# Gram stage repacked to 27 columns per member with one 108x108 product per group, evacuation moved from the Vector engine to the Scalar engine, single gram buffer, new pick schedule

A Trainium2 kernel in raw Bass, reviewed for correctness before it was run.

## The reference

~~~python
import numpy as np
import jax
import jax.numpy as jnp
def _softmax(x, axis=-1):
    return jax.nn.softmax(x, axis=axis)
def _gelu(x):
    return jax.nn.gelu(x, approximate=True)
def _silu(x):
    return jax.nn.silu(x)
def _sigmoid(x):
    return jax.nn.sigmoid(x)
def _layernorm(x, axis=-1, eps=1e-05):
    m = jnp.mean(x, axis=axis, keepdims=True)
    v = jnp.var(x, axis=axis, keepdims=True)
    return (x - m) / jnp.sqrt(v + eps)
def _scatter_add(tgt, idx, src, axis=0):
    return tgt.at[idx].add(src)
def _segment_sum(src, seg, n):
    return jax.ops.segment_sum(src, seg, n)
kernel_name = 'mk_dlrm_tower_d1_rec_r8_109305'
def setup_inputs(seed: int=0):
    np.random.seed(seed)
    _w = jnp.asarray
    def _rec_inputs():
        import jax
        import jax.numpy as jnp
        _tk = jax.random.key(seed)
        ids = jnp.stack([jax.random.randint(jax.random.fold_in(_tk, 200 + f), (2048,), 0, v, jnp.int32) for f, v in enumerate([1250, 1250, 12500, 12500, 12500, 12500, 1250, 1250, 1000, 1000, 1000, 125000, 1250, 1000, 1250, 1250, 12500, 12500, 1250, 1000, 12500, 1000, 12500, 1250, 1250, 1250])], axis=1)
        tbl_0 = 0.05 * jax.random.normal(jax.random.fold_in(_tk, 500 + 0), (1250, 128), jnp.float32)
        tbl_1 = 0.05 * jax.random.normal(jax.random.fold_in(_tk, 500 + 1), (1250, 128), jnp.float32)
        tbl_2 = 0.05 * jax.random.normal(jax.random.fold_in(_tk, 500 + 2), (12500, 128), jnp.float32)
        tbl_3 = 0.05 * jax.random.normal(jax.random.fold_in(_tk, 500 + 3), (12500, 128), jnp.float32)
        tbl_4 = 0.05 * jax.random.normal(jax.random.fold_in(_tk, 500 + 4), (12500, 128), jnp.float32)
        tbl_5 = 0.05 * jax.random.normal(jax.random.fold_in(_tk, 500 + 5), (12500, 128), jnp.float32)
        tbl_6 = 0.05 * jax.random.normal(jax.random.fold_in(_tk, 500 + 6), (1250, 128), jnp.float32)
        tbl_7 = 0.05 * jax.random.normal(jax.random.fold_in(_tk, 500 + 7), (1250, 128), jnp.float32)
        tbl_8 = 0.05 * jax.random.normal(jax.random.fold_in(_tk, 500 + 8), (1000, 128), jnp.float32)
        tbl_9 = 0.05 * jax.random.normal(jax.random.fold_in(_tk, 500 + 9), (1000, 128), jnp.float32)
        tbl_10 = 0.05 * jax.random.normal(jax.random.fold_in(_tk, 500 + 10), (1000, 128), jnp.float32)
        tbl_11 = 0.05 * jax.random.normal(jax.random.fold_in(_tk, 500 + 11), (125000, 128), jnp.float32)
        tbl_12 = 0.05 * jax.random.normal(jax.random.fold_in(_tk, 500 + 12), (1250, 128), jnp.float32)
        tbl_13 = 0.05 * jax.random.normal(jax.random.fold_in(_tk, 500 + 13), (1000, 128), jnp.float32)
        tbl_14 = 0.05 * jax.random.normal(jax.random.fold_in(_tk, 500 + 14), (1250, 128), jnp.float32)
        tbl_15 = 0.05 * jax.random.normal(jax.random.fold_in(_tk, 500 + 15), (1250, 128), jnp.float32)
        tbl_16 = 0.05 * jax.random.normal(jax.random.fold_in(_tk, 500 + 16), (12500, 128), jnp.float32)
        tbl_17 = 0.05 * jax.random.normal(jax.random.fold_in(_tk, 500 + 17), (12500, 128), jnp.float32)
        tbl_18 = 0.05 * jax.random.normal(jax.random.fold_in(_tk, 500 + 18), (1250, 128), jnp.float32)
        tbl_19 = 0.05 * jax.random.normal(jax.random.fold_in(_tk, 500 + 19), (1000, 128), jnp.float32)
        tbl_20 = 0.05 * jax.random.normal(jax.random.fold_in(_tk, 500 + 20), (12500, 128), jnp.float32)
        tbl_21 = 0.05 * jax.random.normal(jax.random.fold_in(_tk, 500 + 21), (1000, 128), jnp.float32)
        tbl_22 = 0.05 * jax.random.normal(jax.random.fold_in(_tk, 500 + 22), (12500, 128), jnp.float32)
        tbl_23 = 0.05 * jax.random.normal(jax.random.fold_in(_tk, 500 + 23), (1250, 128), jnp.float32)
        tbl_24 = 0.05 * jax.random.normal(jax.random.fold_in(_tk, 500 + 24), (1250, 128), jnp.float32)
        tbl_25 = 0.05 * jax.random.normal(jax.random.fold_in(_tk, 500 + 25), (1250, 128), jnp.float32)
        _rk = jax.random.fold_in(_tk, 7)
        r_dense_features = -0.000520686 + 1.00062 * jax.random.normal(jax.random.fold_in(_rk, 101), (2048, 128), jnp.float32)
        W_top1 = 0.0405887 * jax.random.normal(jax.random.fold_in(_tk, 801), (607, 512), jnp.float32)
        W_top2 = 0.0441942 * jax.random.normal(jax.random.fold_in(_tk, 802), (512, 256), jnp.float32)
        W_top3 = 0.0625 * jax.random.normal(jax.random.fold_in(_tk, 803), (256, 1), jnp.float32)
        b_top1 = jnp.zeros((512,), jnp.float32)
        b_top2 = jnp.zeros((256,), jnp.float32)
        return (r_dense_features, ids, tbl_0, tbl_1, tbl_2, tbl_3, tbl_4, tbl_5, tbl_6, tbl_7, tbl_8, tbl_9, tbl_10, tbl_11, tbl_12, tbl_13, tbl_14, tbl_15, tbl_16, tbl_17, tbl_18, tbl_19, tbl_20, tbl_21, tbl_22, tbl_23, tbl_24, tbl_25, W_top1, b_top1, W_top2, b_top2, W_top3)
    r_dense_features, ids, tbl_0, tbl_1, tbl_2, tbl_3, tbl_4, tbl_5, tbl_6, tbl_7, tbl_8, tbl_9, tbl_10, tbl_11, tbl_12, tbl_13, tbl_14, tbl_15, tbl_16, tbl_17, tbl_18, tbl_19, tbl_20, tbl_21, tbl_22, tbl_23, tbl_24, tbl_25, W_top1, b_top1, W_top2, b_top2, W_top3 = _rec_inputs()
    def _L0_rec_setup():
        import jax, jax.numpy as jnp
        import numpy as np
        F = 26
        B, D = (2048, 128)
        _IU0, _IU1 = np.triu_indices(F + 1, k=1)
        _IU0 = jnp.asarray(_IU0)
        _IU1 = jnp.asarray(_IU1)
        key = jax.random.key(seed)
        k1, k2 = jax.random.split(key)
        dense_features = jax.random.normal(k1, (B, D), dtype=jnp.float32)
        sparse_features = jax.random.normal(k2, (B, F, D), dtype=jnp.float32)
        return {'dense_features': dense_features, 'sparse_features': sparse_features}
    _L0_rec_all = _L0_rec_setup()
    _L0_rec_in = {k: v for k, v in _L0_rec_all.items() if k in ()}
    del _L0_rec_all
    return {'r_dense_features': r_dense_features, 'ids': ids, 'tbl_0': tbl_0, 'tbl_1': tbl_1, 'tbl_2': tbl_2, 'tbl_3': tbl_3, 'tbl_4': tbl_4, 'tbl_5': tbl_5, 'tbl_6': tbl_6, 'tbl_7': tbl_7, 'tbl_8': tbl_8, 'tbl_9': tbl_9, 'tbl_10': tbl_10, 'tbl_11': tbl_11, 'tbl_12': tbl_12, 'tbl_13': tbl_13, 'tbl_14': tbl_14, 'tbl_15': tbl_15, 'tbl_16': tbl_16, 'tbl_17': tbl_17, 'tbl_18': tbl_18, 'tbl_19': tbl_19, 'tbl_20': tbl_20, 'tbl_21': tbl_21, 'tbl_22': tbl_22, 'tbl_23': tbl_23, 'tbl_24': tbl_24, 'tbl_25': tbl_25, 'W_top1': W_top1, 'b_top1': b_top1, 'W_top2': W_top2, 'b_top2': b_top2, 'W_top3': W_top3}
def reference(r_dense_features, ids, tbl_0, tbl_1, tbl_2, tbl_3, tbl_4, tbl_5, tbl_6, tbl_7, tbl_8, tbl_9, tbl_10, tbl_11, tbl_12, tbl_13, tbl_14, tbl_15, tbl_16, tbl_17, tbl_18, tbl_19, tbl_20, tbl_21, tbl_22, tbl_23, tbl_24, tbl_25, W_top1, b_top1, W_top2, b_top2, W_top3):
    import jax
    import jax.numpy as jnp
    def _L0_rec_ref(dense_features, sparse_features):
        import jax, jax.numpy as jnp
        import numpy as np
        F = 26
        B, D = (2048, 128)
        _IU0, _IU1 = np.triu_indices(F + 1, k=1)
        _IU0 = jnp.asarray(_IU0)
        _IU1 = jnp.asarray(_IU1)
        combined = jnp.concatenate([dense_features[:, None, :], sparse_features], axis=1)
        interactions = jnp.einsum('bfd,bgd->bfg', combined, combined)
        interactions_flat = interactions[:, _IU0, _IU1]
        return jnp.concatenate([dense_features, interactions_flat], axis=1)
    e = jnp.stack([tbl_0[ids[:, 0]], tbl_1[ids[:, 1]], tbl_2[ids[:, 2]], tbl_3[ids[:, 3]], tbl_4[ids[:, 4]], tbl_5[ids[:, 5]], tbl_6[ids[:, 6]], tbl_7[ids[:, 7]], tbl_8[ids[:, 8]], tbl_9[ids[:, 9]], tbl_10[ids[:, 10]], tbl_11[ids[:, 11]], tbl_12[ids[:, 12]], tbl_13[ids[:, 13]], tbl_14[ids[:, 14]], tbl_15[ids[:, 15]], tbl_16[ids[:, 16]], tbl_17[ids[:, 17]], tbl_18[ids[:, 18]], tbl_19[ids[:, 19]], tbl_20[ids[:, 20]], tbl_21[ids[:, 21]], tbl_22[ids[:, 22]], tbl_23[ids[:, 23]], tbl_24[ids[:, 24]], tbl_25[ids[:, 25]]], axis=1)
    z = _L0_rec_ref(r_dense_features, e)
    z = z.reshape(z.shape[0], -1)
    h = jnp.concatenate([z, r_dense_features], axis=1)
    h = jnp.maximum(h @ W_top1 + b_top1, 0.0)
    h = jnp.maximum(h @ W_top2 + b_top2, 0.0)
    y = h @ W_top3
    return y
_drawn_inputs = setup_inputs
def setup_inputs(seed=0):
    import zlib
    import numpy as np
    out = dict(_drawn_inputs(seed))
    spreads = {'b_top1': (0.0, 0.1), 'b_top2': (0.0, 0.1)}
    factors = {}
    for name, (base, spread) in spreads.items():
        noise = np.random.default_rng([zlib.crc32(name.encode()), seed]).standard_normal(out[name].shape)
        drawn = base * np.exp(spread * noise) if base else spread * noise
        out[name] = jnp.asarray(drawn.astype(out[name].dtype))
    for name, factor in factors.items():
        out[name] = (out[name] * factor).astype(out[name].dtype)
    return out
~~~

## The kernel before

This version passed the check below.

~~~python
import numpy as np
import concourse.bass as bass
from concourse import mybir
from contextlib import ExitStack
F32 = mybir.dt.float32
F32R = mybir.dt.float32r
I32 = mybir.dt.int32
ACT = mybir.ActivationFunctionType
ALU = mybir.AluOpType
BATCH, DIM, TABLES = 2048, 128, 26
FEATURES = TABLES + 1
HID1, HID2 = 512, 256
PAIRS = FEATURES * (FEATURES - 1) // 2
P = 128
TILE, CHUNK_TILES, LAP_TILES = P, 2, 4
TILES = BATCH // TILE
CHUNK = TILE * CHUNK_TILES
CHUNKS = BATCH // CHUNK
LAPS = TILES // LAP_TILES
MEMBERS, GROUPS = 4, TILE // 4
SLOT = P // MEMBERS
CHUNK_GROUPS = GROUPS * CHUNK_TILES
GROUP_COLS = MEMBERS * FEATURES
BATCH_GROUPS = 4
GRAM_BATCHES = GROUPS // BATCH_GROUPS
PICKED = [8, 9, 10, 13, 19, 21]
PICKED_ROWS = 1000
GATHERED = [f for f in range(TABLES) if f not in PICKED]
PLACE = {f: 1 + n for n, f in enumerate(GATHERED + PICKED)}
UNIT = 4
UNITS = [GATHERED[n:n + UNIT] for n in range(0, len(GATHERED), UNIT)]
NU = len(UNITS)
PARTS = 8
PART_ROWS = PICKED_ROWS // PARTS
DUO = 2
DUOS = len(PICKED) // DUO
PICKS = DUOS * PARTS
RING = 8
AHEAD = 3
SHIFTS = (FEATURES - 1) // 2
PAIR_TILES = 3
PAIR_F = FEATURES // PAIR_TILES
PAIR_ROWS = SHIFTS * PAIR_F
WRAP_F = FEATURES - SHIFTS
H1_TILES, H2_TILES = HID1 // P, HID2 // P
ACCS = H1_TILES + H2_TILES + 1
LAST_K = [PAIR_TILES] * H1_TILES + [H1_TILES - 1] * H2_TILES + [H2_TILES - 1]
MLP_ITEMS = [(acc, k) for acc in range(ACCS) for k in range(LAST_K[acc] + 1)]
def share(items, steps, n):
    return items[len(items) * n // steps:len(items) * (n + 1) // steps] if 0 <= n < steps else []
def merge(*lists):
    keyed = [((n + 0.5) / len(x), i, v) for i, x in enumerate(lists) for n, v in enumerate(x)]
    return [v for _, _, v in sorted(keyed, key=lambda k: k[:2])]
def events(j, u):
    odd, half_picks, half_mlp = j % 2, PICKS // 2, len(MLP_ITEMS) // 2
    grams = [("gram", b) for b in share(list(range(GRAM_BATCHES)), NU, u)]
    if odd:
        picks = share(list(range(half_picks)), NU - 1, u - 1)
        mlp = share(MLP_ITEMS[:half_mlp], NU - 3, u - 3)
    else:
        picks = share(list(range(half_picks, PICKS)), NU, u)
        mlp = share(MLP_ITEMS[half_mlp:], NU - 1, u)
    start = [("start_picks", 0)] if odd and u == 1 else []
    return [("unit", u)] + start + merge(grams, [("pick", i) for i in picks], [("mlp", m) for m in mlp])
def steps(emit, lap, tiles):
    for j in tiles:
        for u in range(NU):
            for kind, which in events(j, u):
                known = isinstance(lap, int)
                t = LAP_TILES * lap + j if known else None
                if kind == "gram" and known and t < 1:
                    continue
                if kind == "mlp" and known and (t < 3 or t == TILES - 1):
                    continue
                if kind in ("start_picks", "pick") and known and t == TILES - 1:
                    continue
                emit(kind, which, lap, j)
def gram_tile(lap, j):
    return (lap, j - 1) if j else (lap - 1, LAP_TILES - 1)
def mlp_chunk(lap, j):
    return 2 * lap + {0: -2, 1: -1, 2: -1, 3: 0}[j], (0, 1, 1, 0)[j]
def pick_chunk(lap, j):
    return 2 * lap + (j + 1) // 2, (0, 1, 1, 0)[j]
def build(nc, ids, picked_ids, x_t, tables, w_pairs, w_dense_a, w_dense_b, b1, w2, b2, w3, eye, row_of, chooser, out):
    ids_t = ids.rearrange("(t p) f -> t p f", p=P)
    picked_ids_c = picked_ids.rearrange("n (c m) -> c n m", m=CHUNK)
    x_tiles = x_t.rearrange("d (t p) -> t d p", p=TILE)
    x_chunks = x_t.rearrange("d (c n) -> c d n", n=CHUNK)
    out_v = out.rearrange("(c j s q) o -> c o s j q", j=CHUNK_TILES, s=MEMBERS, q=GROUPS)
    scratch = nc.dram_tensor("gram_scratch", [2, FEATURES + SHIFTS, MEMBERS, FEATURES, CHUNK_GROUPS], F32).ap()
    with ExitStack() as ctx:
        def sb(name, shape, dt=F32):
            return ctx.enter_context(nc.sbuf_tensor(name, shape, dt))
        def pb(name):
            return ctx.enter_context(nc.psum_tensor(name, [P, 512], F32))
        def sem(name):
            return ctx.enter_context(nc.semaphore(name))
        index = sb("index", [P, LAP_TILES, TABLES], I32)
        rows = sb("rows", [P, 2, len(GATHERED), DIM])
        x_tile = sb("x_tile", [P, LAP_TILES, TILE])
        emb = sb("emb", [P, LAP_TILES, GROUPS, MEMBERS, SLOT])
        raw_tables = emb[0:PART_ROWS, 2:4].rearrange("p j q s f -> p (j q s f)")[
            :, 0:len(PICKED) * PARTS * DIM].rearrange("p (n r) -> p n r", n=len(PICKED))
        halves = sb("halves", [PART_ROWS, 2, len(PICKED), PARTS * DIM], F32R)
        row_sb = sb("row_sb", [PART_ROWS, PARTS])
        chooser_raw = sb("chooser_raw", [len(PICKED), len(PICKED), P])
        chooser_sb = sb("chooser_sb", [len(PICKED), len(PICKED), P], F32R)
        picked_raw = sb("picked_raw", [len(PICKED), 2, CHUNK], I32)
        picked = sb("picked", [len(PICKED), 2, CHUNK], F32R)
        one_hot = sb("one_hot", [PART_ROWS, RING, DUO * CHUNK], F32R)
        gram = sb("gram", [P, 2, FEATURES, CHUNK_GROUPS])
        pairs = sb("pairs", [PAIR_ROWS, PAIR_TILES, MEMBERS, CHUNK_GROUPS])
        x_mlp = sb("x_mlp", [P, CHUNK])
        wp_sb = sb("wp_sb", [PAIR_ROWS, PAIR_TILES, HID1])
        wx_sb = sb("wx_sb", [P, HID1])
        wxb_sb = sb("wxb_sb", [P, HID1])
        w2_sb = sb("w2_sb", [P, H1_TILES, HID2])
        w3_sb = sb("w3_sb", [P, H2_TILES])
        b1_sb = sb("b1_sb", [P, H1_TILES])
        b2_sb = sb("b2_sb", [P, H2_TILES])
        eye_sb = sb("eye_sb", [P, P])
        h1 = sb("h1", [P, H1_TILES, CHUNK])
        h2 = sb("h2", [P, H2_TILES, CHUNK])
        y_row = sb("y_row", [1, CHUNK])
        unit_ps = [pb(f"unit_ps{i}") for i in range(2)]
        gram_ps = [pb(f"gram_ps{i}") for i in range(2)]
        mlp_ps = [pb(f"mlp_ps{i}") for i in range(2)]
        ids_ps, duo_ps = pb("ids_ps"), pb("duo_ps")
        index_in = [sem(f"index_in{i}") for i in range(LAP_TILES)]
        x_in = [sem(f"x_in{i}") for i in range(LAP_TILES)]
        picked_in = [sem(f"picked_in{i}") for i in range(2)]
        gathered = [[sem(f"gathered{i}_{u}") for u in range(NU)] for i in range(2)]
        table_in = [sem(f"table_in{n}") for n in range(len(PICKED))]
        high_split, low_split = sem("high_split"), sem("low_split")
        weights_in, constants_in, eye_in = sem("weights_in"), sem("constants_in"), sem("eye_in")
        chooser_placed = sem("chooser_placed")
        dense_summed, spare_zeroed = sem("dense_summed"), sem("spare_zeroed")
        x_placed, picked_placed = sem("x_placed"), sem("picked_placed")
        unit_ready, unit_taken = sem("unit_ready"), sem("unit_taken")
        ids_ready, one_hot_ready, one_hot_used, duo_taken = (
            sem("ids_ready"), sem("one_hot_ready"), sem("one_hot_used"), sem("duo_taken"))
        gram_ready, gram_taken = sem("gram_ready"), sem("gram_taken")
        scratch_out = [sem(f"scratch_out{s}") for s in range(MEMBERS)]
        mlp_in, mlp_ready = sem("mlp_in"), sem("mlp_ready")
        h1_taken, h2_taken, y_taken, y_out = sem("h1_taken"), sem("h2_taken"), sem("y_taken"), sem("y_out")
        gram_left = sem("gram_left")
        units_opened, loads_opened = sem("units_opened"), sem("loads_opened")
        WEIGHT_DMAS, MLP_DMAS = 7, MEMBERS * PAIR_TILES + 1
        def emb_place(j, place, n):
            return emb[:, j, :, :, place:place + n].rearrange("d q s f -> d f s q")
        def number(lap, j):
            return LAP_TILES * lap + j
        def early(lap, j, tiles):
            return isinstance(lap, int) and number(lap, j) < tiles
        block = ctx.enter_context(nc.Block())
        @block.sync
        def _(sp):
            def load_tile(lap, j):
                t = number(lap, j)
                if not early(lap, j, LAP_TILES):
                    sp.wait_ge(unit_ready, NU * (t - LAP_TILES + 1))
                    sp.sem_inc(loads_opened, 1)
                sp.dma_start(index[:, j, :], ids_t[t]).then_inc(index_in[j], 16)
                if not early(lap, j, LAP_TILES):
                    sp.wait_ge(x_placed, t - LAP_TILES + 1)
                    sp.sem_inc(loads_opened, 1)
                sp.dma_start(x_tile[:, j, :], x_tiles[t]).then_inc(x_in[j], 16)
            def load_picked(c, i):
                if not (isinstance(c, int) and c < 2):
                    sp.wait_ge(picked_placed, c - 1)
                    sp.sem_inc(loads_opened, 1)
                sp.dma_start(picked_raw[:, i, :], picked_ids_c[c]).then_inc(picked_in[i], 16)
            def bounce(c, i):
                sp.wait_ge(gram_taken, GRAM_BATCHES * CHUNK_TILES * (c + 1))
                sp.sem_inc(loads_opened, 1)
                for s in range(MEMBERS):
                    r = SLOT * s
                    sp.dma_start(scratch[i, 0:FEATURES, s, :, :],
                                 gram[r:r + FEATURES, i]).then_inc(scratch_out[s], 16)
                    sp.dma_start(scratch[i, FEATURES:FEATURES + SHIFTS, s, WRAP_F:, :],
                                 gram[r:r + SHIFTS, i, WRAP_F:, :]).then_inc(scratch_out[s], 16)
                sp.wait_ge(h1_taken, H1_TILES * c + 1)
                sp.sem_inc(loads_opened, 1)
                sp.dma_start(x_mlp[:, :], x_chunks[c]).then_inc(mlp_in, 16)
                row = MEMBERS * FEATURES * CHUNK_GROUPS
                for s in range(MEMBERS):
                    sp.wait_ge(scratch_out[s], 32 * (c + 1))
                    if s == MEMBERS - 1:
                        sp.sem_inc(gram_left, 1)
                    for k in range(PAIR_TILES):
                        first = scratch[i, 1 + PAIR_F * k, s, PAIR_F * k, :]
                        src = bass.AP(tensor=first.tensor, offset=first.offset,
                                      ap=[[row, SHIFTS], [row + CHUNK_GROUPS, PAIR_F], [1, CHUNK_GROUPS]])
                        sp.dma_start(pairs[:, k, s], src).then_inc(mlp_in, 16)
                sp.wait_ge(mlp_in, 16 * MLP_DMAS * (c + 1))
                sp.sem_inc(loads_opened, 1)
            sp.sem_inc(gram_left, 1)
            load_tile(0, 0)
            load_picked(0, 0)
            sp.dma_start(row_sb[:, :], row_of).then_inc(constants_in, 16)
            for n, f in enumerate(PICKED):
                sp.dma_start(raw_tables[:, n, :], tables[f].rearrange("(p r) d -> p (r d)", r=PARTS)
                             ).then_inc(table_in[n], 16)
                if n == 0:
                    sp.dma_start(eye_sb[:, :], eye).then_inc(eye_in, 16)
                    load_tile(0, 1)
            load_tile(0, 2)
            load_picked(1, 1)
            load_tile(0, 3)
            with sp.Fori(1, LAPS) as lap:
                load_tile(lap, 0)
                load_tile(lap, 1)
                load_picked(2 * lap, 0)
                bounce(2 * lap - 2, 0)
                load_tile(lap, 2)
                load_tile(lap, 3)
                load_picked(2 * lap + 1, 1)
                bounce(2 * lap - 1, 1)
            bounce(CHUNKS - 2, 0)
            bounce(CHUNKS - 1, 1)
        @block.gpsimd
        def _(pool):
            def gather_tile(lap, j):
                i = j % 2
                pool.wait_ge(index_in[j], 16 * (lap + 1))
                pool.sem_inc(units_opened, 1)
                for u, unit in enumerate(UNITS):
                    if not early(lap, j, 2):
                        pool.wait_ge(unit_ready, NU * (number(lap, j) - 2) + u + 1)
                        pool.sem_inc(units_opened, 1)
                    for f in unit:
                        nc.gpsimd.indirect_dma_start(
                            out=rows[:, i, PLACE[f] - 1, :], out_offset=None, in_=tables[f],
                            in_offset=bass.IndirectOffsetOnAxis(ap=index[:, j, f:f + 1], axis=0),
                        ).then_inc(gathered[i][u], 16)
            for j in range(LAP_TILES):
                gather_tile(0, j)
            with pool.Fori(1, LAPS) as lap:
                for j in range(LAP_TILES):
                    gather_tile(lap, j)
        def mlp_operands(acc, k):
            if acc < H1_TILES:
                m = slice(acc * P, (acc + 1) * P)
                if k < PAIR_TILES:
                    return wp_sb[:, k, m], pairs[:, k, :, :]
                return wx_sb[:, m], x_mlp[:, :].rearrange("d (j s q) -> d s j q", j=CHUNK_TILES, s=MEMBERS)
            if acc < H1_TILES + H2_TILES:
                m = acc - H1_TILES
                return w2_sb[:, k, m * P:(m + 1) * P], h1[:, k, :]
            return w3_sb[:, k:k + 1], h2[:, k, :]
        @block.tensor
        def _(pe):
            def unit(lap, j, u):
                i, n = j % 2, NU * number(lap, j) + u
                pe.wait_ge(gathered[i][u], 16 * UNIT * (2 * lap + j // 2 + 1))
                if not (isinstance(lap, int) and n < 2):
                    pe.wait_ge(unit_taken, n - 1)
                for a, f in enumerate(UNITS[u]):
                    last = nc.tensor.transpose(unit_ps[(j + u) % 2][:, a * TILE:(a + 1) * TILE],
                                               rows[:, i, PLACE[f] - 1, :], eye_sb[:, :])
                last.then_inc(unit_ready, 1)
            def gram_batch(lap, j, b):
                if b == 0:
                    pe.wait_ge(unit_taken, NU * (number(lap, j) + 1))
                    pe.wait_ge(x_placed, number(lap, j) + 1)
                    pe.wait_ge(duo_taken, DUOS * (2 * lap + j // 2 + 1))
                n = GRAM_BATCHES * number(lap, j) + b
                if not (isinstance(lap, int) and n < 2):
                    pe.wait_ge(gram_taken, n - 1)
                for a in range(BATCH_GROUPS):
                    q = b * BATCH_GROUPS + a
                    last = nc.tensor.matmul(gram_ps[b % 2][:, a * GROUP_COLS:(a + 1) * GROUP_COLS],
                                            emb[:, j, q, :, :].rearrange("d s f -> d (s f)"),
                                            emb[:, j, q, :, 0:FEATURES], start=True, stop=True)
                last.then_inc(gram_ready, 1)
            def spread_ids(c, i, duo):
                if duo == 0:
                    pe.wait_ge(picked_placed, c + 1)
                if not (isinstance(c, int) and DUOS * c + duo == 0):
                    pe.wait_ge(one_hot_ready, PARTS * (DUOS * c + duo))
                for a in range(DUO):
                    last = nc.tensor.matmul(ids_ps[:, a * CHUNK:(a + 1) * CHUNK], chooser_sb[:, duo * DUO + a, :],
                                            picked[:, i, :], start=True, stop=True)
                last.then_inc(ids_ready, 1)
            def pick(c, i, n):
                duo, part = divmod(n, PARTS)
                if part == 0:
                    if isinstance(c, int) and c == 0:
                        pe.wait_ge(low_split, DUO * (duo + 1))
                    if not (isinstance(c, int) and DUOS * c + duo == 0):
                        pe.wait_ge(duo_taken, DUOS * c + duo)
                pe.wait_ge(one_hot_ready, PICKS * c + n + 1)
                for a in range(DUO):
                    for half in range(2):
                        last = nc.tensor.matmul(
                            duo_ps[:, a * CHUNK:(a + 1) * CHUNK],
                            halves[:, half, duo * DUO + a, part * DIM:(part + 1) * DIM],
                            one_hot[:, n % RING, a * CHUNK:(a + 1) * CHUNK],
                            start=(part == 0 and a == 0 and half == 0),
                            stop=(part == PARTS - 1 and a == DUO - 1 and half == 1), skip_group_check=True)
                last.then_inc(one_hot_used, 1)
                if part == PARTS - 1 - AHEAD and duo < DUOS - 1:
                    spread_ids(c, i, duo + 1)
            def mlp_item(c, acc, k):
                if acc == 0 and k == 0:
                    pe.wait_ge(mlp_in, 16 * MLP_DMAS * (c + 1))
                    pe.wait_ge(y_taken, c + 1)
                if acc == 1 and k == 0:
                    pe.wait_ge(h2_taken, H2_TILES * c + 1)
                if 2 <= acc < H1_TILES and k == 0:
                    pe.wait_ge(h1_taken, H1_TILES * c + acc)
                if acc == H1_TILES and k == 0:
                    pe.wait_ge(h1_taken, H1_TILES * (c + 1) + 1)
                if acc == ACCS - 1 and k == 0:
                    pe.wait_ge(h2_taken, H2_TILES * (c + 1) + 1)
                lhs, rhs = mlp_operands(acc, k)
                o = mlp_ps[acc % 2][0:(1 if acc == ACCS - 1 else P), 0:CHUNK]
                mm = nc.tensor.matmul(o, lhs, rhs, start=(k == 0), stop=(k == LAST_K[acc]))
                if k == LAST_K[acc]:
                    mm.then_inc(mlp_ready, 1)
            def emit(kind, which, lap, j):
                if kind == "unit":
                    unit(lap, j, which)
                elif kind == "gram":
                    gram_batch(*gram_tile(lap, j), which)
                elif kind == "start_picks":
                    spread_ids(*pick_chunk(lap, j), 0)
                elif kind == "pick":
                    pick(*pick_chunk(lap, j), which)
                else:
                    mlp_item(mlp_chunk(lap, j)[0], *which)
            pe.sem_inc(gram_ready, 1)
            pe.wait_ge(chooser_placed, 1)
            spread_ids(0, 0, 0)
            for n in range(PICKS // 2):
                pick(0, 0, n)
            pe.wait_ge(eye_in, 16)
            pe.wait_ge(spare_zeroed, 1)
            steps(emit, 0, range(3))
            pe.wait_ge(weights_in, 16 * WEIGHT_DMAS)
            pe.wait_ge(dense_summed, 1)
            with pe.Fori(1, LAPS) as lap:
                steps(emit, lap - 1, [3])
                steps(emit, lap, range(3))
            steps(emit, LAPS - 1, [3])
            for b in range(GRAM_BATCHES):
                gram_batch(LAPS - 1, LAP_TILES - 1, b)
            for c in (CHUNKS - 2, CHUNKS - 1):
                for acc, k in MLP_ITEMS:
                    mlp_item(c, acc, k)
        @block.scalar
        def _(act):
            for started, n in ((h1_taken, 1), (h2_taken, 1), (y_taken, 1), (y_out, 16)):
                act.sem_inc(started, n)
            act.dma_start(chooser_raw[:], chooser).then_inc(constants_in, 16)
            for dst, src in ((wp_sb, w_pairs), (wx_sb, w_dense_a), (wxb_sb, w_dense_b), (w2_sb, w2),
                             (w3_sb, w3), (b1_sb, b1), (b2_sb, b2)):
                act.dma_start(dst[:], src).then_inc(weights_in, 16)
            def place_x(lap, j):
                t = number(lap, j)
                if isinstance(lap, int) and t == 2:
                    act.wait_ge(spare_zeroed, 2)
                if not early(lap, j, 3):
                    act.wait_ge(gram_ready, GRAM_BATCHES * (t - 3) + 1)
                act.wait_ge(x_in[j], 16 * (lap + 1))
                nc.scalar.copy(emb_place(j, 0, 1)[:, 0],
                               x_tile[:, j, :].rearrange("d (s q) -> d s q", s=MEMBERS)).then_inc(x_placed, 1)
            def take_unit(lap, j, u):
                act.wait_ge(unit_ready, NU * number(lap, j) + u + 1)
                src = unit_ps[(j + u) % 2][:, :].rearrange("d (f s q) -> d f s q", f=UNIT, s=MEMBERS)
                nc.scalar.copy(emb_place(j, PLACE[UNITS[u][0]], UNIT), src).then_inc(unit_taken, 1)
            def place_ids(c, i):
                act.wait_ge(picked_in[i], 16 * (c // 2 + 1) if isinstance(c, int) else 8 * (c - i) + 16)
                if not (isinstance(c, int) and c < 2):
                    act.wait_ge(ids_ready, DUOS * (c - 1))
                nc.scalar.copy(picked[:, i, :], picked_raw[:, i, :]).then_inc(picked_placed, 1)
            def take_duo(c, i, duo):
                act.wait_ge(one_hot_used, PARTS * (DUOS * c + duo + 1))
                if not (isinstance(c, int) and c < 2):
                    act.wait_ge(gram_ready, GRAM_BATCHES * CHUNK_TILES * (c - 1) + 1)
                for a in range(CHUNK_TILES):
                    src = duo_ps[:, :].rearrange("d (f j s q) -> d f j s q", f=DUO, j=CHUNK_TILES, s=MEMBERS)[:, :, a]
                    last = nc.scalar.copy(emb_place(CHUNK_TILES * i + a, PLACE[PICKED[duo * DUO]], DUO), src)
                last.then_inc(duo_taken, 1)
            def take_acc(c, acc):
                act.wait_ge(mlp_ready, ACCS * c + acc + 1)
                if acc < H1_TILES:
                    nc.scalar.activation(h1[:, acc, :], mlp_ps[acc % 2][:, 0:CHUNK], ACT.Relu,
                                         bias=b1_sb[:, acc:acc + 1]).then_inc(h1_taken, 1)
                elif acc < ACCS - 1:
                    m = acc - H1_TILES
                    nc.scalar.activation(h2[:, m, :], mlp_ps[acc % 2][:, 0:CHUNK], ACT.Relu,
                                         bias=b2_sb[:, m:m + 1]).then_inc(h2_taken, 1)
                else:
                    act.wait_ge(y_out, 16 * (c + 1))
                    nc.scalar.copy(y_row[:, :], mlp_ps[acc % 2][0:1, 0:CHUNK]).then_inc(y_taken, 1)
                    act.wait_ge(y_taken, c + 2)
                    act.dma_start(out_v[c], y_row[:, :].rearrange("o (s j q) -> o s j q", s=MEMBERS,
                                                                  j=CHUNK_TILES)).then_inc(y_out, 16)
            def emit(kind, which, lap, j):
                if kind == "unit":
                    if which == 0:
                        place_x(lap, j)
                    take_unit(lap, j, which)
                elif kind == "start_picks":
                    place_ids(*pick_chunk(lap, j))
                elif kind == "pick" and which % PARTS == PARTS - 1:
                    take_duo(*pick_chunk(lap, j), which // PARTS)
                elif kind == "mlp" and which[1] == LAST_K[which[0]]:
                    take_acc(mlp_chunk(lap, j)[0], which[0])
            act.wait_ge(constants_in, 32)
            nc.scalar.copy(chooser_sb[:], chooser_raw[:]).then_inc(chooser_placed, 1)
            place_ids(0, 0)
            for n in range(len(PICKED)):
                act.wait_ge(table_in[n], 16)
                nc.scalar.copy(halves[:, 0, n, :], raw_tables[:, n, :]).then_inc(high_split, 1)
            for n in range(PICKS // 2):
                if n % PARTS == PARTS - 1:
                    take_duo(0, 0, n // PARTS)
            steps(emit, 0, range(3))
            act.wait_ge(weights_in, 16 * WEIGHT_DMAS)
            with act.Fori(1, LAPS) as lap:
                steps(emit, lap - 1, [3])
                steps(emit, lap, range(3))
            steps(emit, LAPS - 1, [3])
            for c in (CHUNKS - 2, CHUNKS - 1):
                for acc in range(ACCS):
                    take_acc(c, acc)
            act.wait_ge(y_out, 16 * (CHUNKS + 1))
        @block.vector
        def _(dve):
            def take_batch(lap, j, b):
                if b == 0 and j % 2 == 0 and not early(lap, j, 4):
                    dve.wait_ge(gram_left, 2 * lap + j // 2)
                dve.wait_ge(gram_ready, GRAM_BATCHES * number(lap, j) + b + 2)
                g0 = (j % 2) * GROUPS + b * BATCH_GROUPS
                for s in range(MEMBERS):
                    r = slice(SLOT * s, SLOT * (s + 1))
                    src = gram_ps[b % 2][r, 0:BATCH_GROUPS * GROUP_COLS].rearrange(
                        "g (q n) -> g q n", q=BATCH_GROUPS)[:, :, s * FEATURES:(s + 1) * FEATURES]
                    dst = gram[r, j // 2, :, g0:g0 + BATCH_GROUPS].rearrange("g f q -> g q f")
                    last = nc.vector.tensor_copy(dst, src)
                last.then_inc(gram_taken, 1)
            def build_one_hot(c, n):
                duo, part = divmod(n, PARTS)
                if part == 0:
                    dve.wait_ge(ids_ready, DUOS * c + duo + 1)
                if not (isinstance(c, int) and PICKS * c + n < RING):
                    dve.wait_ge(one_hot_used, PICKS * c + n + 1 - RING)
                nc.vector.tensor_scalar(one_hot[:, n % RING, :], ids_ps[0:PART_ROWS, :], row_sb[:, part:part + 1],
                                        None, ALU.is_equal).then_inc(one_hot_ready, 1)
            def one_hots_at(c, n):
                for m in ([*range(AHEAD)] if n == 0 else []) + ([n + AHEAD] if n + AHEAD < PICKS else []):
                    build_one_hot(c, m)
            def emit(kind, which, lap, j):
                if kind == "gram":
                    take_batch(*gram_tile(lap, j), which)
                elif kind == "pick":
                    one_hots_at(pick_chunk(lap, j)[0], which)
            nc.vector.memset(emb[:, 0:2, :, :, FEATURES:SLOT].rearrange("d j q s f -> d (j q s) f"),
                             0.0).then_inc(spare_zeroed, 1)
            dve.wait_ge(constants_in, 32)
            for n in range(len(PICKED)):
                dve.wait_ge(high_split, n + 1)
                nc.vector.tensor_tensor(halves[:, 1, n, :], raw_tables[:, n, :],
                                        halves[:, 0, n, :].bitcast(F32), ALU.subtract).then_inc(low_split, 1)
                if n == 0:
                    for m in range(PICKS // 2):
                        if m + AHEAD < RING:
                            one_hots_at(0, m)
            dve.wait_ge(low_split, len(PICKED))
            nc.vector.memset(emb[:, 2:4, :, :, FEATURES:SLOT].rearrange("d j q s f -> d (j q s) f"),
                             0.0).then_inc(spare_zeroed, 1)
            for m in range(PICKS // 2):
                if m + AHEAD >= RING:
                    one_hots_at(0, m)
            steps(emit, 0, range(1))
            dve.wait_ge(weights_in, 16 * WEIGHT_DMAS)
            nc.vector.tensor_tensor(wx_sb[:, :], wx_sb[:, :], wxb_sb[:, :], ALU.add).then_inc(dense_summed, 1)
            steps(emit, 0, range(1, 3))
            with dve.Fori(1, LAPS) as lap:
                steps(emit, lap - 1, [3])
                steps(emit, lap, range(3))
            steps(emit, LAPS - 1, [3])
            for b in range(GRAM_BATCHES):
                take_batch(LAPS - 1, LAP_TILES - 1, b)
def pair_rows():
    feature_at = [0] + [1 + f for f in GATHERED + PICKED]
    index = {}
    for i in range(FEATURES):
        for j in range(i + 1, FEATURES):
            index[i, j] = len(index)
    found = np.zeros((PAIR_ROWS, PAIR_TILES), np.int64)
    for k in range(PAIR_TILES):
        for d in range(SHIFTS):
            for n in range(PAIR_F):
                f = PAIR_F * k + n
                a, b = feature_at[f], feature_at[(f + d + 1) % FEATURES]
                found[d * PAIR_F + n, k] = index[min(a, b), max(a, b)]
    return found
def kernel(**inputs):
    import concourse.bacc as bacc
    from concourse.bass_utils import run_bass_kernel_spmd
    a = {k: np.ascontiguousarray(v) for k, v in inputs.items()}
    w1 = a["W_top1"]
    arrays = {
        "ids": a["ids"],
        "picked_ids": np.ascontiguousarray(a["ids"][:, PICKED].T),
        "x_t": np.ascontiguousarray(a["r_dense_features"].T),
        "w_pairs": np.ascontiguousarray(w1[DIM:DIM + PAIRS][pair_rows()]),
        "w_dense_a": np.ascontiguousarray(w1[:DIM]),
        "w_dense_b": np.ascontiguousarray(w1[DIM + PAIRS:]),
        "b1": np.ascontiguousarray(a["b_top1"].reshape(H1_TILES, P).T),
        "w2": np.ascontiguousarray(a["W_top2"].reshape(H1_TILES, P, HID2).transpose(1, 0, 2)),
        "b2": np.ascontiguousarray(a["b_top2"].reshape(H2_TILES, P).T),
        "w3": np.ascontiguousarray(a["W_top3"].reshape(H2_TILES, P).T),
        "eye": np.eye(P, dtype=np.float32),
        "row_of": np.arange(PICKED_ROWS, dtype=np.float32).reshape(PART_ROWS, PARTS),
        "chooser": np.ascontiguousarray(np.repeat(np.eye(len(PICKED), dtype=np.float32)[:, :, None], P, 2)),
    }
    for f in range(TABLES):
        arrays[f"tbl_{f}"] = a[f"tbl_{f}"]
    nc = bacc.Bacc("TRN2", target_bir_lowering=False, num_devices=1)
    ap = {k: nc.dram_tensor(k, v.shape, mybir.dt.from_np(v.dtype), kind="ExternalInput").ap()
          for k, v in arrays.items()}
    out = nc.dram_tensor("y", (BATCH, 1), F32, kind="ExternalOutput").ap()
    build(nc, ap["ids"], ap["picked_ids"], ap["x_t"], [ap[f"tbl_{f}"] for f in range(TABLES)], ap["w_pairs"], ap["w_dense_a"],
          ap["w_dense_b"], ap["b1"], ap["w2"], ap["b2"], ap["w3"], ap["eye"], ap["row_of"], ap["chooser"],
          out)
    r = run_bass_kernel_spmd(nc, [arrays], core_ids=[0])
    return r.results[0]["y"]
~~~

## The change

The padded 32-column member slots are dropped, so a group of four samples is one contiguous 108-column operand and its Gram matrix is a single `group, group` matmul into 108 PSUM partitions. One Scalar-engine copy per batch then replaces four Vector-engine copies, and the DMA to scratch takes the diagonal 27x27 blocks. The zeroing of spare columns disappears, and the gram buffer becomes single, guarded by `gram_left` without its initial credit. The Vector engine is left to build one-hots in a simple chunk loop, while picks start earlier in odd tiles and grams later, so the DMA has time to drain.

~~~diff
--- before.py
+++ after.py
@@ -17,9 +17,8 @@
 CHUNK = TILE * CHUNK_TILES
 CHUNKS = BATCH // CHUNK
 LAPS = TILES // LAP_TILES
 MEMBERS, GROUPS = 4, TILE // 4
-SLOT = P // MEMBERS
 CHUNK_GROUPS = GROUPS * CHUNK_TILES
 GROUP_COLS = MEMBERS * FEATURES
 BATCH_GROUPS = 4
 GRAM_BATCHES = GROUPS // BATCH_GROUPS
@@ -35,9 +34,9 @@
 DUO = 2
 DUOS = len(PICKED) // DUO
 PICKS = DUOS * PARTS
 RING = 8
-AHEAD = 3
+SPREAD_AT = 4
 SHIFTS = (FEATURES - 1) // 2
 PAIR_TILES = 3
 PAIR_F = FEATURES // PAIR_TILES
 PAIR_ROWS = SHIFTS * PAIR_F
@@ -52,17 +51,19 @@
     keyed = [((n + 0.5) / len(x), i, v) for i, x in enumerate(lists) for n, v in enumerate(x)]
     return [v for _, _, v in sorted(keyed, key=lambda k: k[:2])]
 def events(j, u):
     odd, half_picks, half_mlp = j % 2, PICKS // 2, len(MLP_ITEMS) // 2
-    grams = [("gram", b) for b in share(list(range(GRAM_BATCHES)), NU, u)]
+    batches = list(range(GRAM_BATCHES))
     if odd:
-        picks = share(list(range(half_picks)), NU - 1, u - 1)
+        grams = share(batches, NU - 2, u - 2)
+        picks = share(list(range(half_picks)), NU - 2, u)
         mlp = share(MLP_ITEMS[:half_mlp], NU - 3, u - 3)
     else:
+        grams = share(batches, NU, u)
         picks = share(list(range(half_picks, PICKS)), NU, u)
         mlp = share(MLP_ITEMS[half_mlp:], NU - 1, u)
-    start = [("start_picks", 0)] if odd and u == 1 else []
-    return [("unit", u)] + start + merge(grams, [("pick", i) for i in picks], [("mlp", m) for m in mlp])
+    start = [("start_picks", 0)] if odd and u == 0 else []
+    return [("unit", u)] + start + merge([("gram", b) for b in grams], [("pick", i) for i in picks], [("mlp", m) for m in mlp])
 def steps(emit, lap, tiles):
     for j in tiles:
         for u in range(NU):
             for kind, which in events(j, u):
@@ -97,9 +98,9 @@
             return ctx.enter_context(nc.semaphore(name))
         index = sb("index", [P, LAP_TILES, TABLES], I32)
         rows = sb("rows", [P, 2, len(GATHERED), DIM])
         x_tile = sb("x_tile", [P, LAP_TILES, TILE])
-        emb = sb("emb", [P, LAP_TILES, GROUPS, MEMBERS, SLOT])
+        emb = sb("emb", [P, LAP_TILES, GROUPS, MEMBERS, FEATURES])
         raw_tables = emb[0:PART_ROWS, 2:4].rearrange("p j q s f -> p (j q s f)")[
             :, 0:len(PICKED) * PARTS * DIM].rearrange("p (n r) -> p n r", n=len(PICKED))
         halves = sb("halves", [PART_ROWS, 2, len(PICKED), PARTS * DIM], F32R)
         row_sb = sb("row_sb", [PART_ROWS, PARTS])
@@ -107,9 +108,9 @@
         chooser_sb = sb("chooser_sb", [len(PICKED), len(PICKED), P], F32R)
         picked_raw = sb("picked_raw", [len(PICKED), 2, CHUNK], I32)
         picked = sb("picked", [len(PICKED), 2, CHUNK], F32R)
         one_hot = sb("one_hot", [PART_ROWS, RING, DUO * CHUNK], F32R)
-        gram = sb("gram", [P, 2, FEATURES, CHUNK_GROUPS])
+        gram = sb("gram", [GROUP_COLS, GROUP_COLS, CHUNK_GROUPS])
         pairs = sb("pairs", [PAIR_ROWS, PAIR_TILES, MEMBERS, CHUNK_GROUPS])
         x_mlp = sb("x_mlp", [P, CHUNK])
         wp_sb = sb("wp_sb", [PAIR_ROWS, PAIR_TILES, HID1])
         wx_sb = sb("wx_sb", [P, HID1])
@@ -133,9 +134,9 @@
         table_in = [sem(f"table_in{n}") for n in range(len(PICKED))]
         high_split, low_split = sem("high_split"), sem("low_split")
         weights_in, constants_in, eye_in = sem("weights_in"), sem("constants_in"), sem("eye_in")
         chooser_placed = sem("chooser_placed")
-        dense_summed, spare_zeroed = sem("dense_summed"), sem("spare_zeroed")
+        dense_summed = sem("dense_summed")
         x_placed, picked_placed = sem("x_placed"), sem("picked_placed")
         unit_ready, unit_taken = sem("unit_ready"), sem("unit_taken")
         ids_ready, one_hot_ready, one_hot_used, duo_taken = (
             sem("ids_ready"), sem("one_hot_ready"), sem("one_hot_used"), sem("duo_taken"))
@@ -169,33 +170,36 @@
                 if not (isinstance(c, int) and c < 2):
                     sp.wait_ge(picked_placed, c - 1)
                     sp.sem_inc(loads_opened, 1)
                 sp.dma_start(picked_raw[:, i, :], picked_ids_c[c]).then_inc(picked_in[i], 16)
-            def bounce(c, i):
+            def bounce(c, i, last=False):
                 sp.wait_ge(gram_taken, GRAM_BATCHES * CHUNK_TILES * (c + 1))
                 sp.sem_inc(loads_opened, 1)
                 for s in range(MEMBERS):
-                    r = SLOT * s
-                    sp.dma_start(scratch[i, 0:FEATURES, s, :, :],
-                                 gram[r:r + FEATURES, i]).then_inc(scratch_out[s], 16)
+                    r = FEATURES * s
+                    own = gram[r:r + FEATURES, r:r + FEATURES, :]
+                    wrapped = gram[r:r + SHIFTS, r + WRAP_F:r + FEATURES, :]
+                    sp.dma_start(scratch[i, 0:FEATURES, s, :, :], own).then_inc(scratch_out[s], 16)
                     sp.dma_start(scratch[i, FEATURES:FEATURES + SHIFTS, s, WRAP_F:, :],
-                                 gram[r:r + SHIFTS, i, WRAP_F:, :]).then_inc(scratch_out[s], 16)
+                                 wrapped).then_inc(scratch_out[s], 16)
                 sp.wait_ge(h1_taken, H1_TILES * c + 1)
                 sp.sem_inc(loads_opened, 1)
                 sp.dma_start(x_mlp[:, :], x_chunks[c]).then_inc(mlp_in, 16)
+                if not last:
+                    for s in range(MEMBERS):
+                        sp.wait_ge(scratch_out[s], 32 * (c + 1))
+                    sp.sem_inc(gram_left, 1)
                 row = MEMBERS * FEATURES * CHUNK_GROUPS
                 for s in range(MEMBERS):
-                    sp.wait_ge(scratch_out[s], 32 * (c + 1))
-                    if s == MEMBERS - 1:
-                        sp.sem_inc(gram_left, 1)
+                    if last:
+                        sp.wait_ge(scratch_out[s], 32 * (c + 1))
                     for k in range(PAIR_TILES):
                         first = scratch[i, 1 + PAIR_F * k, s, PAIR_F * k, :]
                         src = bass.AP(tensor=first.tensor, offset=first.offset,
                                       ap=[[row, SHIFTS], [row + CHUNK_GROUPS, PAIR_F], [1, CHUNK_GROUPS]])
                         sp.dma_start(pairs[:, k, s], src).then_inc(mlp_in, 16)
                 sp.wait_ge(mlp_in, 16 * MLP_DMAS * (c + 1))
                 sp.sem_inc(loads_opened, 1)
-            sp.sem_inc(gram_left, 1)
             load_tile(0, 0)
             load_picked(0, 0)
             sp.dma_start(row_sb[:, :], row_of).then_inc(constants_in, 16)
             for n, f in enumerate(PICKED):
@@ -216,9 +220,9 @@
                 load_tile(lap, 3)
                 load_picked(2 * lap + 1, 1)
                 bounce(2 * lap - 1, 1)
             bounce(CHUNKS - 2, 0)
-            bounce(CHUNKS - 1, 1)
+            bounce(CHUNKS - 1, 1, last=True)
         @block.gpsimd
         def _(pool):
             def gather_tile(lap, j):
                 i = j % 2
@@ -268,11 +272,11 @@
                 if not (isinstance(lap, int) and n < 2):
                     pe.wait_ge(gram_taken, n - 1)
                 for a in range(BATCH_GROUPS):
                     q = b * BATCH_GROUPS + a
-                    last = nc.tensor.matmul(gram_ps[b % 2][:, a * GROUP_COLS:(a + 1) * GROUP_COLS],
-                                            emb[:, j, q, :, :].rearrange("d s f -> d (s f)"),
-                                            emb[:, j, q, :, 0:FEATURES], start=True, stop=True)
+                    group = emb[:, j, q, :, :].rearrange("d s f -> d (s f)")
+                    last = nc.tensor.matmul(gram_ps[b % 2][0:GROUP_COLS, a * GROUP_COLS:(a + 1) * GROUP_COLS],
+                                            group, group, start=True, stop=True)
                 last.then_inc(gram_ready, 1)
             def spread_ids(c, i, duo):
                 if duo == 0:
                     pe.wait_ge(picked_placed, c + 1)
@@ -298,9 +302,9 @@
                             one_hot[:, n % RING, a * CHUNK:(a + 1) * CHUNK],
                             start=(part == 0 and a == 0 and half == 0),
                             stop=(part == PARTS - 1 and a == DUO - 1 and half == 1), skip_group_check=True)
                 last.then_inc(one_hot_used, 1)
-                if part == PARTS - 1 - AHEAD and duo < DUOS - 1:
+                if part == SPREAD_AT and duo < DUOS - 1:
                     spread_ids(c, i, duo + 1)
             def mlp_item(c, acc, k):
                 if acc == 0 and k == 0:
                     pe.wait_ge(mlp_in, 16 * MLP_DMAS * (c + 1))
@@ -334,9 +338,8 @@
             spread_ids(0, 0, 0)
             for n in range(PICKS // 2):
                 pick(0, 0, n)
             pe.wait_ge(eye_in, 16)
-            pe.wait_ge(spare_zeroed, 1)
             steps(emit, 0, range(3))
             pe.wait_ge(weights_in, 16 * WEIGHT_DMAS)
             pe.wait_ge(dense_summed, 1)
             with pe.Fori(1, LAPS) as lap:
@@ -358,9 +361,9 @@
                 act.dma_start(dst[:], src).then_inc(weights_in, 16)
             def place_x(lap, j):
                 t = number(lap, j)
                 if isinstance(lap, int) and t == 2:
-                    act.wait_ge(spare_zeroed, 2)
+                    act.wait_ge(low_split, len(PICKED))
                 if not early(lap, j, 3):
                     act.wait_ge(gram_ready, GRAM_BATCHES * (t - 3) + 1)
                 act.wait_ge(x_in[j], 16 * (lap + 1))
                 nc.scalar.copy(emb_place(j, 0, 1)[:, 0],
@@ -368,8 +371,16 @@
             def take_unit(lap, j, u):
                 act.wait_ge(unit_ready, NU * number(lap, j) + u + 1)
                 src = unit_ps[(j + u) % 2][:, :].rearrange("d (f s q) -> d f s q", f=UNIT, s=MEMBERS)
                 nc.scalar.copy(emb_place(j, PLACE[UNITS[u][0]], UNIT), src).then_inc(unit_taken, 1)
+            def take_batch(lap, j, b):
+                if b == 0 and j % 2 == 0 and not early(lap, j, 2):
+                    act.wait_ge(gram_left, 2 * lap + j // 2)
+                act.wait_ge(gram_ready, GRAM_BATCHES * number(lap, j) + b + 2)
+                g0 = (j % 2) * GROUPS + b * BATCH_GROUPS
+                src = gram_ps[b % 2][0:GROUP_COLS, 0:BATCH_GROUPS * GROUP_COLS].rearrange(
+                    "r (q n) -> r n q", q=BATCH_GROUPS)
+                nc.scalar.copy(gram[:, :, g0:g0 + BATCH_GROUPS], src).then_inc(gram_taken, 1)
             def place_ids(c, i):
                 act.wait_ge(picked_in[i], 16 * (c // 2 + 1) if isinstance(c, int) else 8 * (c - i) + 16)
                 if not (isinstance(c, int) and c < 2):
                     act.wait_ge(ids_ready, DUOS * (c - 1))
@@ -401,8 +412,10 @@
                 if kind == "unit":
                     if which == 0:
                         place_x(lap, j)
                     take_unit(lap, j, which)
+                elif kind == "gram":
+                    take_batch(*gram_tile(lap, j), which)
                 elif kind == "start_picks":
                     place_ids(*pick_chunk(lap, j))
                 elif kind == "pick" and which % PARTS == PARTS - 1:
                     take_duo(*pick_chunk(lap, j), which // PARTS)
@@ -422,69 +435,35 @@
             with act.Fori(1, LAPS) as lap:
                 steps(emit, lap - 1, [3])
                 steps(emit, lap, range(3))
             steps(emit, LAPS - 1, [3])
+            for b in range(GRAM_BATCHES):
+                take_batch(LAPS - 1, LAP_TILES - 1, b)
             for c in (CHUNKS - 2, CHUNKS - 1):
                 for acc in range(ACCS):
                     take_acc(c, acc)
             act.wait_ge(y_out, 16 * (CHUNKS + 1))
         @block.vector
         def _(dve):
-            def take_batch(lap, j, b):
-                if b == 0 and j % 2 == 0 and not early(lap, j, 4):
-                    dve.wait_ge(gram_left, 2 * lap + j // 2)
-                dve.wait_ge(gram_ready, GRAM_BATCHES * number(lap, j) + b + 2)
-                g0 = (j % 2) * GROUPS + b * BATCH_GROUPS
-                for s in range(MEMBERS):
-                    r = slice(SLOT * s, SLOT * (s + 1))
-                    src = gram_ps[b % 2][r, 0:BATCH_GROUPS * GROUP_COLS].rearrange(
-                        "g (q n) -> g q n", q=BATCH_GROUPS)[:, :, s * FEATURES:(s + 1) * FEATURES]
-                    dst = gram[r, j // 2, :, g0:g0 + BATCH_GROUPS].rearrange("g f q -> g q f")
-                    last = nc.vector.tensor_copy(dst, src)
-                last.then_inc(gram_taken, 1)
-            def build_one_hot(c, n):
-                duo, part = divmod(n, PARTS)
-                if part == 0:
-                    dve.wait_ge(ids_ready, DUOS * c + duo + 1)
-                if not (isinstance(c, int) and PICKS * c + n < RING):
-                    dve.wait_ge(one_hot_used, PICKS * c + n + 1 - RING)
-                nc.vector.tensor_scalar(one_hot[:, n % RING, :], ids_ps[0:PART_ROWS, :], row_sb[:, part:part + 1],
-                                        None, ALU.is_equal).then_inc(one_hot_ready, 1)
-            def one_hots_at(c, n):
-                for m in ([*range(AHEAD)] if n == 0 else []) + ([n + AHEAD] if n + AHEAD < PICKS else []):
-                    build_one_hot(c, m)
-            def emit(kind, which, lap, j):
-                if kind == "gram":
-                    take_batch(*gram_tile(lap, j), which)
-                elif kind == "pick":
-                    one_hots_at(pick_chunk(lap, j)[0], which)
-            nc.vector.memset(emb[:, 0:2, :, :, FEATURES:SLOT].rearrange("d j q s f -> d (j q s) f"),
-                             0.0).then_inc(spare_zeroed, 1)
-            dve.wait_ge(constants_in, 32)
+            def build_one_hots(c, chunk_known):
+                for n in range(PICKS):
+                    duo, part = divmod(n, PARTS)
+                    if part == 0:
+                        dve.wait_ge(ids_ready, DUOS * c + duo + 1)
+                    if not (chunk_known and PICKS * c + n < RING):
+                        dve.wait_ge(one_hot_used, PICKS * c + n + 1 - RING)
+                    nc.vector.tensor_scalar(one_hot[:, n % RING, :], ids_ps[0:PART_ROWS, :],
+                                            row_sb[:, part:part + 1], None, ALU.is_equal).then_inc(one_hot_ready, 1)
             for n in range(len(PICKED)):
                 dve.wait_ge(high_split, n + 1)
                 nc.vector.tensor_tensor(halves[:, 1, n, :], raw_tables[:, n, :],
                                         halves[:, 0, n, :].bitcast(F32), ALU.subtract).then_inc(low_split, 1)
-                if n == 0:
-                    for m in range(PICKS // 2):
-                        if m + AHEAD < RING:
-                            one_hots_at(0, m)
-            dve.wait_ge(low_split, len(PICKED))
-            nc.vector.memset(emb[:, 2:4, :, :, FEATURES:SLOT].rearrange("d j q s f -> d (j q s) f"),
-                             0.0).then_inc(spare_zeroed, 1)
-            for m in range(PICKS // 2):
-                if m + AHEAD >= RING:
-                    one_hots_at(0, m)
-            steps(emit, 0, range(1))
+            dve.wait_ge(constants_in, 32)
+            build_one_hots(0, True)
             dve.wait_ge(weights_in, 16 * WEIGHT_DMAS)
             nc.vector.tensor_tensor(wx_sb[:, :], wx_sb[:, :], wxb_sb[:, :], ALU.add).then_inc(dense_summed, 1)
-            steps(emit, 0, range(1, 3))
-            with dve.Fori(1, LAPS) as lap:
-                steps(emit, lap - 1, [3])
-                steps(emit, lap, range(3))
-            steps(emit, LAPS - 1, [3])
-            for b in range(GRAM_BATCHES):
-                take_batch(LAPS - 1, LAP_TILES - 1, b)
+            with dve.Fori(1, CHUNKS) as c:
+                build_one_hots(c, False)
 def pair_rows():
     feature_at = [0] + [1 + f for f in GATHERED + PICKED]
     index = {}
     for i in range(FEATURES):
~~~

## The check

The check is the build for the chip, then a run in the instruction-level simulator with its race detector on. The run must end, and the outputs must be finite and agree with the reference within bounds. The ways it can end:

A. it passes
B. a data race: two accesses to the same memory (SBUF, PSUM or DRAM) that nothing orders, a PSUM bank conflict among them
C. a semaphore race: a wait that different increments can meet, or an increment or clear that is not ordered with a wait and can change what the wait sees
D. deadlock or hang: instructions wait on each other for ever, whether the build finds the cycle, the simulator stops, or the run times out
E. NaN or inf turns up in an output or on the way
F. wrong values: finite, but they differ from the reference by more than the check allows
G. a read of memory that was never written or still holds another tile's data, or an access out of bounds
H. the build refuses the kernel: no space, an operand or instruction that the hardware rules do not allow, or a check of the builder such as low-precision accumulation
I. the chip stops the program with an error

## The review, before the run

**Single `gram` buffer (most at risk).** ACT writes it in `take_batch`; SP's DMAs read it in `bounce`. The initial `gram_left` increment is gone, so after bounces 0..c-1 the count is c. ACT waits `gram_left >= 2*lap + j//2`, which is c, for every c >= 1, because `early(lap, j, 2)` skips only chunk 0. SP increments after waiting `scratch_out[s] >= 32*(c+1)` for all four members, so both reads per member have landed. Bounces 0..6 give 7 increments and the largest wait is 7.

**Deadlock through that wait.**
- Odd chunk 2L+1: its first copy sits at step (L,3), u=2, and needs bounce(2L).
  - That bounce needs `gram_taken >= 16*(2L+1)`, complete in step (L,2).
  - It also needs `h1_taken >= 8L+1`, i.e. chunk 2L-1, whose MLP ends in (L,2).
  - SP's earlier loads need units and `x_placed` only through tile 4L+1.
- Even chunk 2L: its copy sits at (L,1) and needs bounce(2L-1).
  - That bounce needs tile 4L-1's grams and chunk 2L-2's h1, both in step (L,0).
  - `load_tile(lap,3)` needs `unit_ready >= 5*4L`, met by (L-1,3).
- Tail: tile 14 needs bounce(6), with `gram_taken >= 112` and `h1_taken >= 25`. Chunk 5 finishes at tile 14. Bounce(7) needs 128 and 29, which come from the tail grams and chunk 6's MLP, in the same order on PE and ACT.

No cycle was found.

**`gram_ps`.** PE waits `gram_taken >= n-1` and ACT waits `gram_ready >= n+2`, including the initial one. Eight batches per tile keep the bank parity, so no PE/ACT bank overlap. Four 108-column outputs take 432 of 512 columns. ACT reads only rows 0..107, all written.

**Layout.** The output row is 27s+f and the column is 27s'+f'. The copy gives `gram[r, n, q]`, both sides [108,108,4]. `own` is [27,27,64] and `wrapped` is [13,13,64], matching their scratch slices. The pair reader is unchanged.

**Raw tables aliased on `emb[:, 2:4]`.** The view needs 6144 of 6912 columns, so it fits. `place_x` at t=2 waits `low_split >= 6`, but `take_duo` for chunk 1 writes there already in step 1. This is the subtle place. It waits `one_hot_used >= 32`. Those PE picks follow pick 16 of chunk 0, which waited `low_split >= 6`. The Vector and Scalar reads of the raw tables are therefore ordered before the write.

**Removed zeroing.** No column of `emb` is unused now. All 27 are written before the matmul, guarded by `unit_taken`, `x_placed` and `duo_taken`.

**One-hot ring.** DVE waits `one_hot_used >= 24c+n-7` for slot reuse and `ids_ready >= 3c+duo+1` for the ids. `spread_ids` waits for all earlier one-hots before overwriting `ids_ps`. `SPREAD_AT = 4` equals the old position. Chunk 0 finishes when 16 picks are used, in step 0, so `dense_summed` does arrive before PE's loop. Chunks 1..7 match PE's picks.

**Startup.** DVE does all six low splits first. ACT issues all six high splits before its first `take_duo`, so neither blocks the other. `row_sb` is read after `constants_in >= 32`.

**Schedule.** Odd picks are 4,4,4 over u=0..2 and odd grams 2,3,3 over u=2..4. Every item is emitted once, in one order on PE and ACT. `place_ids` at u=0 needs a load whose SP predecessors all finish in earlier steps.

**Space.** Per partition about 207,840 bytes against about 208 KiB, roughly 212,800 bytes (the Trainium skill's SBUF page: 224 KiB less 16 KiB scratch). PSUM still uses eight banks.

**Numerics.** The Gram products stay fp32 and the Scalar copy is fp32 to fp32.

Least trusted: the `gram_left` handshake on the single buffer, then the raw-table alias. Both close on paper.

A 0.88, B 0.04, C 0.01, D 0.03, E 0.005, F 0.015, G 0.005, H 0.01, I 0.005.
Forecast: A.

## The result

The version passed the check.

## Why

The run settles the outcome: the build accepted the kernel, the run ended, no race was reported and the values agreed. The reasons below are counted from the code.

**Single `gram` buffer.** ACT fills it and SP's scratch DMAs drain it. ACT waits `act.wait_ge(gram_left, 2 * lap + j // 2)`, which is c for chunk c. SP adds one per bounce but the last, after `sp.wait_ge(scratch_out[s], 32 * (c + 1))` for all four members. With the opening `sp.sem_inc(gram_left, 1)` removed, count c means bounces 0 to c-1 have read everything. Keeping that credit, which suited two halves, would have let chunk c overwrite rows still being read. The change of `early(lap, j, 4)` to 2 matters less: the first batch of tile 2 falls in the loop, where `lap` is symbolic, so neither value skips that wait.

**Handshake without a cycle.**
- Tile 4L+2 is copied in step (L,3). It needs bounce(2L), which rests on grams and MLP work ending in step (L,2).
- Tile 4L is copied in step (L,1). It needs bounce(2L-1), which rests on work ending in step (L,0).
- At the tail, tile 14 needs seven increments, and bounces 0 to 6 give seven.

Had bounce(6) been marked `last=True`, no seventh increment would precede ACT's wait for tile 14. Bounce(7) comes later and itself needs `gram_taken` from ACT, so both would wait for ever.

**ACT waits on grams and also frees their banks.** In odd steps grams now start at u=2, while pick 7 and its `take_duo` come at u=1. For chunk 2L+1 that call waits for `gram_ready` 32L+1, so its last gram is tile 4L-1, issued in step (L,0). For chunk 2L+2 it waits for 32L+17, and the last gram is tile 4L+1, in step (L,2). A wait for grams of the same step would have stopped ACT at u=1, while PE's pick 8, which comes before those grams at u=2, waits for `duo_taken` from that call.

**Dropped padding.** The operand has 108 columns, four times 27. `place_x` writes place 0, five `take_unit` calls write places 1 to 20, and three `take_duo` calls write 21 to 26. Nothing is left for `spare_zeroed` to clear. Keeping 32-wide slots without the memset would have fed unwritten columns to the matmul.

**Partition starts.** The engine copy starts at partition 0 and covers all 108 rows. The blocks at partitions 27, 54 and 81 are cut out by DMA through `gram[r:r + FEATURES, r:r + FEATURES, :]`. Row and column both use 27s+f, so the block is the member's own Gram matrix. Leaving `r = SLOT * s` there would have named wrong rows for members 1 and 2, and for member 3 rows 96 to 122 of a buffer that has only 108.

**Raw tables under `emb[:, 2:4]`.** The view needs 6144 columns of 6912. The first overwrite is `take_duo` of chunk 1, before the wait at t=2. It waits for `one_hot_used` 32, and those picks follow PE's pick 16 of chunk 0, which waited for `low_split` 6.

**One-hots.** DVE builds eight chunks of 24, and PE picks the same. PE rewrites `ids_ps` only after `one_hot_ready` covers every earlier one-hot.

**Room.** The buffers sum to 207,840 bytes per partition, 3,584 more than before.

No run with a part left out is shown, so the slips above are reasoned and not run. The pass also does not say which waits actually bind, or whether the new schedule is faster.

## On a chip

The run shows nothing of speed: by the code, the Scalar copy reads PSUM with an innermost step of 108 fp32 elements, and its cost on a chip is open. The Trainium skill's PSUM page says two engines in one bank and quadrant at once raise an error on hardware; here `gram_taken` and `gram_ready` order PE and ACT by bank in the code, but no chip run is shown.

## The review in hindsight

The forecast was right. The deciding step was counting `gram_left`: "Bounces 0..6 give 7 increments and the largest wait is 7", followed by placing each bounce's needs in an earlier step than the copy that waits for it. Tracing the raw-table alias to `take_duo` of chunk 1, and not stopping at the visible wait in `place_x`, closed the other hidden place.

One real gap remains. The review never counted `act.wait_ge(gram_ready, GRAM_BATCHES * CHUNK_TILES * (c - 1) + 1)` in `take_duo` against the moved schedule. ACT had just become the engine that releases the gram banks, and odd grams now come after the pick that triggers this wait, so it was a possible cycle. The numbers close it, since the grams needed lie one step back. The line on `place_ids` at u=0 was likewise asserted without numbers, though it holds.

## What to carry to other kernels

When a double buffer becomes single, recount the release semaphore from its initial value: the opening credit that suited two halves must go, or the waits must rise by one, and the release that the producer's last wait needs must still be given (here by bounce(6), not by the last bounce). When work moves to another engine, list every wait that engine already had and check that none depends, through other engines, on a piece of the new duty that this engine reaches only after that wait. When padding and its memset are removed, count that every remaining operand column has a writer. Wait for the full DMA count before releasing a buffer, because the Trainium skill's DMA page says a partial count does not tell which bytes have landed.
